# A change to a kernel

A Trainium2 kernel in raw Bass. Each change is traced through the code before it is run; then its result is given, and at the end why.

## The inputs

From the reference program:

~~~python
kernel_name = 'mk_cond_resid_d4_seqx_r4_8ca259'
~~~

The reference program's inputs, by name, type and shape:

~~~text
x: float32 [64, 64, 512]
itok_B_0_3: int32 [64]
itok_B_0_6: int32 [64]
itok_B_0_7: int32 [64]
itok_B_1_198: int32 [64]
L0_cond_W_base: float32 [512, 512]
L0_cond_Wt: float32 [512, 512]
L0_cond_A: float32 [4, 16, 512]
L0_cond_B_w: float32 [4, 512, 16]
L0_cond_Wp: float32 [512, 512]
L0_cond_scaling: float32 [4]
L1_cond_W: float32 [512, 512]
L1_cond_A: float32 [8, 16, 512]
L1_cond_Bm: float32 [8, 512, 16]
L1_cond_scalings: float32 [8]
L2_cond_weights: float32 [8, 64, 64]
L3_cond_weights: float32 [200, 64, 64]
~~~

## The kernel

This version passes the check below. Parts that the changes do not touch are left out, as marked.

~~~python
from contextlib import ExitStack
import concourse.bass as bass
from concourse import mybir
ALU = mybir.AluOpType
ACT = mybir.ActivationFunctionType
F32 = mybir.dt.float32
F32R = mybir.dt.float32r
I32 = mybir.dt.int32
PART = 128
BATCH = 64
SEQ = 64
D = 512
RANK = 16
# ... lines 14 to 17 left out
KC = D // PART
PAIRS = BATCH * SEQ // PART
QUAD = 4
QUADS = PAIRS // QUAD
W3_FIRST = 12
W3_TURN = 4
# ... lines 24 to 26 left out
ZR = 4 * RANK
W2J = E2 * SEQ // PART
def wait(eng, sem, value):
    if not isinstance(value, int) or value > 0:
        eng.wait_ge(sem, value)
def build(nc, x, e0_ids, e1_ids, e2_ids, e3_ids, w_base, w_t, a0, b0, w_p, s0, w1, a1, b1, s1, w2, w3, out):
    ctx = ExitStack()
    with ctx:
        def sb(name, shape, dt=F32, of=ctx):
            return of.enter_context(nc.sbuf_tensor(name, shape, dt))
        def sem(name):
            return ctx.enter_context(nc.semaphore(name))
        v_table = nc.dram_tensor("v_table", [EF * RANK + R1, D], F32, kind="Internal").ap()
        ident = sb("ident", [PART, PART])
        ident2 = sb("ident2", [PART, SEQ])
        blank = sb("blank", [PART, PART])
        owner = sb("owner", [PART, E1])
        ids = sb("ids", [PART, 4, BATCH], I32)
        ids_row = sb("ids_row", [1, 4, BATCH], I32)
        ids_f = sb("ids_f", [1, 4, BATCH], F32R)
        ones_row = sb("ones_row", [1, PART], F32R)
        one = sb("one", [1, PART])
        code_part = sb("code_part", [1, 3, BATCH], I32)
        ef_code = sb("ef_code", [1, PAIRS], I32)
        ef_code2 = sb("ef_code2", [1, PAIRS // 2], I32)
        g_code = sb("g_code", [1, QUADS], I32)
        lane = sb("lane", [PART, PAIRS], I32)
        lane64 = sb("lane64", [PART, PAIRS], I32)
        w3_rows = sb("w3_rows", [PART, PAIRS], I32)
# ... lines 56 to 58 left out
        ef_ids = sb("ef_ids", [PART, 3, BATCH])
        v_rows = sb("v_rows", [PART, 2, QUADS], I32)
        first = ExitStack()
        w1_sb = sb("w1_sb", [PART, KC, KC, PART], of=first)
        wp_sb = sb("wp_sb", [PART, KC, D], of=first)
        first.close()
        g01 = sb("g01", [PART, 2, KC, D], F32R)
        second = ExitStack()
# ... lines 67 to 76 stand in the diff
        yy = [sb(f"yy{u}", [PART, KC, 2, PART], F32R) for u in range(QUAD)]
        wb = sb("wb", [PART, 2, KC, D], F32R)
        g1 = sb("g1", [PART, 2, KC, D], F32R)
        a0_sb = sb("a0_sb", [R0, D])
        a1_sb = sb("a1_sb", [PART, D])
        b0_sb = sb("b0_sb", [PART, E0, KC, RANK])
        b1_sb = sb("b1_sb", [PART, E1, KC, RANK])
        s0_sb = sb("s0_sb", [PART, E0])
        s1_sb = sb("s1_sb", [PART, E1])
        w2_sb = sb("w2_sb", [PART, W2J, SEQ])
        b0_now = sb("b0_now", [PART, KC, E0, RANK])
        b1_by = sb("b1_by", [PART, KC, E1, RANK])
        a0T = sb("a0T", [PART, KC, R0])
        a1T = sb("a1T", [PART, 2, KC, R1], F32R)
        vu = sb("vu", [PART, D])
        v0T = sb("v0T", [PART, KC, 2, R0], F32R)
        gu1T = sb("gu1T", [PART, D])
        v1 = sb("v1", [PART, D])
        cross_sum = sb("cross_sum", [PART, R0])
        cross = sb("cross", [PART, 2, R0])
        v0g1_low = sb("v0g1_low", [R0, D])
        v0g1 = sb("v0g1", [PART, D])
        v_tab = sb("v_tab", [PART, E1 // 2, D])
        u_tab = sb("u_tab", [PART, KC, E0 + E1, RANK])
# ... lines 101 to 118 stand in the diff
        ident2_set = sem("ident2_set")
        ids_in, ids_f_set = sem("ids_in"), sem("ids_f_set")
        ids_spread, ids_set = sem("ids_spread"), sem("ids_set")
        a1_in = sem("a1_in")
        w1_in = [sem(f"w1_in{k}") for k in range(KC)]
        wb_in = [sem(f"wb_in{k}") for k in range(KC)]
        a0_in, wt_in = sem("a0_in"), sem("wt_in")
        wp_in = [sem(f"wp_in{h}") for h in range(2)]
        b0_in, b1_in, w2_in = sem("b0_in"), sem("b1_in"), sem("w2_in")
        w3_in = [sem(f"w3_in{n}") for n in range(3)]
        w3_more = sem("w3_more")
        w1_plus, wb_plus = sem("w1_plus"), sem("wb_plus")
        b_scaled = sem("b_scaled")
        w3_plus = sem("w3_plus")
        setup_ps = sem("setup_ps")
        setup_act = sem("setup_act")
        setup_dve = sem("setup_dve")
        table_out = sem("table_out")
        iota_set, code_step, code_set, rows_set = sem("iota_set"), sem("code_step"), sem("code_set"), sem("rows_set")
        v_rows_set = sem("v_rows_set")
        w2_placed = sem("w2_placed")
        p_done, p_set = sem("p_done"), sem("p_set")
        x_in = [sem(f"x_in{h}") for h in range(2)]
        y_done, yh_set, yl_set = sem("y_done"), sem("yh_set"), sem("yl_set")
        yf_set = sem("yf_set")
        u_placed = sem("u_placed")
        z_done, z_set = sem("z_done"), sem("z_set")
        v_in = sem("v_in")
        v_done = sem("v_done")
        o_done, o_set, o_set_dve = sem("o_done"), sem("o_set"), sem("o_set_dve")
        o_out = [sem(f"o_out{h}") for h in range(2)]
        x_rows = x.rearrange("(n b) s d -> n (b s) d", b=2).rearrange("n p d -> p n d")
        out_rows = out.rearrange("(n b) s d -> n (b s) d", b=2).rearrange("n p d -> p n d")
# ... lines 152 to 158 stand in the diff
                     "g01_0", "g01_1", "g01_2", "g01_3"]
# ... lines 160 to 172 stand in the diff
        def bank_of(name):
            return bank[ORDER[name]]
        block = ctx.enter_context(nc.Block())
        @block.sync
        def _(sp):
# ... lines 178 to 180 left out
            def load_wb(k):
                sp.dma_start(wb_sb[:, k, :], wb_rows[:, k, :]).then_inc(wb_in[k], 16)
            for k in range(KC):
                sp.dma_start(w1_sb[:, k, :, :], w1_rows[:, k, :, :]).then_inc(w1_in[k], 16)
                if k < 2:
                    load_wb(k)
            for h in range(2):
                sp.dma_start(wp_sb[:, 2 * h:2 * h + 2, :], wp_rows[:, 2 * h:2 * h + 2, :]).then_inc(wp_in[h], 16)
            load_wb(2)
            sp.dma_start(a1_sb[:, :], a1.rearrange("f r d -> (f r) d")).then_inc(a1_in, 16)
            sp.dma_start(a0_sb[:, :], a0.rearrange("e r d -> (e r) d")).then_inc(a0_in, 16)
            sp.dma_start(w2_sb[:, :, :], w2.rearrange("e (a j) d -> (e a) j d", j=W2J)).then_inc(w2_in, 16)
            sp.dma_start(s0_sb[:, :], s0.partition_broadcast(PART)).then_inc(b0_in, 16)
            sp.dma_start(b0_sb[:, :, :, :], b0.rearrange("e (p s) r -> p e s r", s=KC)).then_inc(b0_in, 16)
            sp.dma_start(wt_sb[:, :, :], w_t.rearrange("(c p) d -> p c d", p=PART)).then_inc(wt_in, 16)
# ... lines 196 to 207 stand in the diff
                sp.dma_start(out_rows[:, PAIRS - QUAD + u, :], o_sb[:, u, :]).then_inc(o_out[u // 2], 16)
            def store(i, h):
                sp.wait_ge(o_set, 2 * i + h + 1)
# ... lines 211 to 234 stand in the diff
                sp.wait_ge(o_out[h], 16 * (QUADS - 1) + 32)
        @block.gpsimd
        def _(pool):
            nc.gpsimd.memset(ident[:, :], 0.0).then_inc(ones_set, 1)
            nc.gpsimd.iota(lane[:, :], pattern=[[0, PAIRS]], base=0, channel_multiplier=1).then_inc(iota_set, 1)
# ... lines 240 to 243 left out
            nc.gpsimd.affine_select(out=owner[:, :], in_=owner[:, :], compare_op=ALU.is_ge, fill=0.0,
                                    base=0, pattern=[[-RANK, E1]], channel_multiplier=1).then_inc(ones_set, 1)
            pool.wait_ge(ones_set, 3)
            nc.gpsimd.affine_select(out=owner[:, :], in_=owner[:, :], compare_op=ALU.is_ge, fill=0.0,
                                    base=RANK - 1, pattern=[[RANK, E1]], channel_multiplier=-1).then_inc(ident_set, 1)
            def gather_w3(pairs):
                for j in pairs:
                    pool.indirect_dma_start(
                        out=w3_all[:, j, :], out_offset=None, in_=w3_flat,
                        in_offset=bass.IndirectOffsetOnAxis(ap=w3_rows[:, j:j + 1], axis=0)
                    ).then_inc(w3_in[min(j // QUAD, 2)] if j < W3_FIRST else w3_more, 16)
            def fetch_v(i):
                wait(pool, v_done, 2 * QUAD * i)
                for h in range(2):
                    pool.indirect_dma_start(
                        out=v_sel[:, h, :], out_offset=None, in_=v_table,
                        in_offset=bass.IndirectOffsetOnAxis(ap=v_rows[:, h, i:i + 1], axis=0)
                    ).then_inc(v_in, 16)
            def place_u(i, h):
                code = pool.value_load(ef_code2[0:1, bass.ds(QUAD // 2 * i + h, 1)], min_val=0, max_val=(E0 * E1) ** 4 - 1)
                for u in range(2):
                    for b in range(2):
# ... lines 266 to 272 stand in the diff
                pool.wait_ge(wb_in[k], 16)
                blk = wb_sb[:, k, PART * k:PART * k + PART]
                nc.gpsimd.tensor_tensor(blk, blk, ident[:, :], ALU.add).then_inc(wb_plus, 1)
# ... lines 276 to 282 left out
            gather_w3(range(0, 1))
            plus_wb(2)
            gather_w3(range(1, 5))
            plus_wb(3)
# ... lines 287 to 312 stand in the diff
                act.dma_start(ids_row[:, n, :], t.partition_broadcast(1)).then_inc(ids_in, 16)
            def read(name, dst, src):
                act.wait_ge(setup_ps, place[name] + 1)
                nc.scalar.activation(dst, src, ACT.Copy).then_inc(setup_act, 1)
            def high(dst, src):
                nc.scalar.activation(dst, src, ACT.Copy).then_inc(setup_act, 1)
# ... lines 319 to 333 left out
            read("vu", vu[:, :], bank_of("vu"))
# ... lines 335 to 338 left out
                 bank_of("v1").rearrange("p (s n) -> p s n", s=KC))
            act.wait_ge(setup_dve, DVE_DONE["vuT"])
            read("vuT", u_tab[:, :, 0:E0, :].rearrange("p k e r -> p k (e r)"), vuT[:, :, 1, :])
# ... lines 342 to 397 stand in the diff
        @block.vector
        def _(dve):
            def link(ins):
# ... lines 401 to 404 left out
            def find_w3_rows():
                dve.wait_ge(iota_set, 1)
                for b in range(2):
                    half = slice(SEQ * b, SEQ * b + SEQ)
                    link(nc.vector.tensor_scalar(lane64[half, :], lane[half, :], float(-SEQ * b), None, ALU.add))
                    last = nc.vector.scalar_tensor_tensor(
                        out=w3_rows[half, :], in0=ids[half, 3, :].rearrange("p (j b) -> p b j", b=2)[:, b],
                        scalar=float(SEQ), in1=lane64[half, :], op0=ALU.mult, op1=ALU.add)
# ... lines 413 to 415 left out
            def find_row_shift():
# ... lines 417 to 420 left out
                for g in range(4):
                    rows = slice(2 * RANK * g, 2 * RANK * g + 2 * RANK)
                    link(nc.vector.scalar_tensor_tensor(
                        out=row_shift[rows, :], in0=is_e[rows, :], scalar=float(RANK - EF * RANK), in1=lane[rows, 0:1],
# ... lines 425 to 427 left out
            def find_v_rows():
                dve.wait_ge(ids_set, 1)
# ... lines 430 to 434 left out
                for g in range(4):
                    rows = slice(2 * RANK * g, 2 * RANK * g + 2 * RANK)
                    step = 5 - 2 * (g % 2)
                    pick = ef_ids[rows, 2, :].rearrange("p (i c) -> p c i", i=QUADS)[:, g:g + step + 1:step]
                    nc.vector.scalar_tensor_tensor(
                        out=v_rows[rows, :, :], in0=pick, scalar=float(RANK),
                        in1=row_shift[rows, :].unsqueeze(2).to_broadcast([2 * RANK, 2, QUADS]),
                        op0=ALU.mult, op1=ALU.add).then_inc(v_rows_set, 1)
# ... lines 443 to 447 left out
            def read(name, dst, src, in1, op):
                dve.wait_ge(setup_ps, place[name] + 1)
                nc.vector.tensor_tensor(dst, src, in1, op).then_inc(setup_dve, 1)
            def low(dst, src, high, ready):
                dve.wait_ge(setup_act, ACT_DONE[ready])
                nc.vector.tensor_tensor(dst, src, high.bitcast(F32), ALU.subtract).then_inc(setup_dve, 1)
# ... lines 454 to 456 left out
            def low_wb(k):
                if k == 0:
                    dve.wait_ge(setup_dve, DVE_DONE["wb_high_0"])
                    nc.vector.tensor_tensor(wb[:, 1, 0, :], wb_sb[:, 0, :], wb[:, 0, 0, :].bitcast(F32),
                                            ALU.subtract).then_inc(setup_dve, 1)
# ... lines 462 to 467 left out
            nc.vector.tensor_copy(ones_row[:, :], one[:, :]).then_inc(ids_f_set, 1)
            dve.wait_ge(ident_set, 2)
            for b in range(2):
                half = slice(SEQ * b, SEQ * b + SEQ)
# ... lines 472 to 474 left out
            nc.vector.tensor_copy(wb[:, 0, 0, :], wb_sb[:, 0, :]).then_inc(setup_dve, 1)
            low_wb(0)
            low_g1(0)
            dve.wait_ge(ids_in, 64)
            nc.vector.tensor_copy(ids_f[:, :, :], ids_row[:, :, :]).then_inc(ids_f_set, 1)
# ... lines 480 to 486 stand in the diff
            link(nc.vector.scalar_tensor_tensor(out=code_part[:, 0, :], in0=ids_row[:, 1, :], scalar=float(E0),
                                                in1=ids_row[:, 0, :], op0=ALU.mult, op1=ALU.add))
            ef = code_part[:, 0, :].rearrange("p (j b) -> p b j", b=2)
# ... lines 490 to 495 left out
            for to in (code_part[:, 1, 0:BATCH // 2], code_part[:, 2, 0:BATCH // 4], g_code[:, :]):
                two = src.rearrange("p (j b) -> p b j", b=2)
                last = nc.vector.scalar_tensor_tensor(out=to, in0=two[:, 1], scalar=step_of, in1=two[:, 0],
                                                      op0=ALU.mult, op1=ALU.add)
                src, step_of = to, step_of * step_of
                if to.shape[1] > QUADS:
# ... lines 502 to 504 left out
            def copy(name, dst, src):
                dve.wait_ge(setup_ps, place[name] + 1)
                nc.vector.tensor_copy(dst, src).then_inc(setup_dve, 1)
# ... lines 508 to 514 left out
            w2_bank = bank_of("w2T")[0:SEQ, :].rearrange("p (j g a) -> p g a j", j=W2J, g=E2)
            eye = ident[0:SEQ, 0:SEQ].rearrange("p (a j) -> p a j", j=W2J).unsqueeze(1).to_broadcast([SEQ, E2, SEQ // W2J, W2J])
            for b in range(2):
# ... lines 518 to 532 stand in the diff
                    dve.wait_ge(w3_in[i], 16 * QUAD if i < 2 else 16 * (W3_FIRST - 2 * QUAD))
                else:
                    dve.wait_ge(w3_more, 16 * W3_TURN * (i - 2))
                if to is w3_now:
                    wait(dve, p_done, 2 * QUAD * i)
                nc.vector.tensor_tensor(to[:, :, :], w3_all[:, bass.ds(QUAD * i, QUAD), :], ident2[:, :].unsqueeze(1).to_broadcast([PART, QUAD, SEQ]),
                                        ALU.add).then_inc(w3_plus, 1)
            def load_g(i):
                return dve.value_load(g_code[0:1, bass.ds(i, 1)], min_val=0, max_val=E2 ** (2 * QUAD) - 1)
            def place_w2(i, to=w2_sel):
                if to is w2_sel:
                    wait(dve, p_done, 2 * QUAD * i)
                code = load_g(i)
                for u in range(QUAD):
                    for b in range(2):
                        g = (code >> (3 * (2 * u + b))) & (E2 - 1)
                        rows = slice(SEQ * b, SEQ * b + SEQ)
# ... lines 550 to 575 stand in the diff
            place_w2(1, w2_next)
            dve.wait_ge(setup_act, ACT_DONE["v0T"])
            vuT = bank_of("vuT").rearrange("p (k m r) -> p k m r", k=KC, m=2)
# ... lines 579 to 581 left out
            add_w3(0)
            copy("cross", cross_sum[:, :], bank_of("cross")[:, R0:2 * R0])
            dve.wait_ge(setup_dve, DVE_DONE["cross_lows"])
            read("cross", cross_sum[:, :], bank_of("cross")[:, 0:R0], cross_sum[:, :], ALU.add)
            dve.wait_ge(setup_dve, DVE_DONE["cross"])
            nc.vector.tensor_tensor(cross[:, 0, :], cross_sum[:, :], is_e[:, :].to_broadcast([PART, R0]),
                                    ALU.mult).then_inc(setup_dve, 1)
            dve.wait_ge(setup_dve, DVE_DONE["cross_even"])
            nc.vector.tensor_tensor(cross[:, 1, :], cross_sum[:, :], cross[:, 0, :],
                                    ALU.subtract).then_inc(setup_dve, 1)
            add_w3(1, w3_next)
# ... lines 593 to 610 stand in the diff
            turn(QUADS - 1, ahead=False, more=False)
            copy_out(QUADS - 1, 1)
        @block.tensor
        def _(pe):
            def free_bank(name):
                last = None
                for before in list(ORDER)[:place[name]]:
# ... lines 618 to 621 left out
                if last in DVE_DONE:
                    pe.wait_ge(setup_dve, DVE_DONE[last])
            def mm(dst, lhsT, rhs, start, stop):
                return nc.tensor.matmul(dst, lhsT, rhs, start=start, stop=stop)
            def gu1T_part(chunks):
                for k in chunks:
                    for a, b in ((0, 0), (0, 1), (1, 0)):
                        last = mm(bank_of("gu1T"), a1T[:, a, k, :], wb[:, b, k, :],
                                  k == 0 and a == b == 0, k == KC - 1 and a == 1)
                return last
            def flip(name, src, chunks, rows=PART):
                for k in range(chunks):
                    last = nc.tensor.transpose(bank_of(name)[:, rows * k:rows * k + rows],
                                               src[:, PART * k:PART * k + PART], ident[0:rows, 0:rows])
                last.then_inc(setup_ps, 1)
# ... lines 637 to 641 left out
            def g01_high():
                pe.wait_ge(setup_act, ACT_DONE["g1_0"])
                pe.wait_ge(setup_dve, DVE_DONE["wb_high_0"])
                for t in range(KC):
                    g01_part(0, t, ((0, 0),))
            def g01_step(k, blocks=range(KC)):
                pe.wait_ge(setup_dve, max(DVE_DONE[f"g1_{k}"], DVE_DONE[f"wb_low_{k}"]))
                for t in blocks:
                    last = g01_part(k, t, ((0, 1), (1, 0)) if k == 0 else ((0, 0), (0, 1), (1, 0)))
                    if k == KC - 1:
                        last.then_inc(setup_ps, 1)
            def keep_warm(count):
                for _ in range(count):
                    mm(o_ps[3][:, 0:SEQ], blank[:, :], blank[:, 0:SEQ], True, True)
# ... lines 656 to 658 left out
            def flip_w1(k):
# ... lines 660 to 663 left out
                last.then_inc(setup_ps, 1)
            flip_w1(0)
            keep_warm(6)
            g01_high()
# ... lines 668 to 674 stand in the diff
            pe.wait_ge(ids_set, 1)
            flip_w1(3)
            for s in range(KC):
# ... lines 678 to 683 left out
                last.then_inc(setup_ps, 1)
# ... lines 685 to 692 left out
            for n in range(W2J):
                last = nc.tensor.transpose(bank_of("w2T")[0:SEQ, PART * n:PART * n + PART],
                                           w2_sb[:, n, :], ident[:, :])
            last.then_inc(setup_ps, 1)
            g01_step(2)
            free_bank("vu")
            pe.wait_ge(b_scaled, 1)
            pe.wait_ge(setup_dve, DVE_DONE["a0T"])
            pe.wait_ge(setup_act, ACT_DONE["wpT_2"])
            pe.wait_ge(wt_in, 16)
            for s in range(KC):
                mm(bank_of("vu")[0:R0, :], b0_now[:, s, :, :].rearrange("p e r -> p (e r)"), wpT[:, s, :],
                   s == 0, s == KC - 1)
                last = mm(bank_of("vu")[R0:, :], a0T[:, s, :], wt_sb[:, s, :], s == 0, s == KC - 1)
            last.then_inc(setup_ps, 1)
            free_bank("gu1T")
            pe.wait_ge(setup_dve, max(DVE_DONE["a1T"], DVE_DONE["wb_low_1"]))
            gu1T_part(range(0, 2))
            free_bank("vuT")
            pe.wait_ge(setup_act, ACT_DONE["vu"])
            flip("vuT", vu, KC)
            pe.wait_ge(setup_dve, DVE_DONE["wb_low_3"])
            gu1T_part(range(2, KC)).then_inc(setup_ps, 1)
# ... lines 716 to 720 left out
            last.then_inc(setup_ps, 1)
            free_bank("cross")
            pe.wait_ge(setup_dve, DVE_DONE["vuT"])
            for k in range(KC):
                both = (0, v0T[:, k, :, :].rearrange("p h r -> p (h r)"), 2 * R0)
                high = (1, v0T[:, k, 0, :], R0)
                for a, rhs, n in ((high, both) if k == KC - 1 else (both, high)):
                    last = mm(bank_of("cross")[:, 0:n], a1T[:, a, k, :], rhs, k == 0 and a == 0, k == KC - 1 and a == 0)
            last.then_inc(setup_ps, 1)
            free_bank("gu1")
            pe.wait_ge(setup_act, ACT_DONE["gu1T"])
            flip("gu1", gu1T, KC)
# ... lines 733 to 750 stand in the diff
                            to = slice(SEQ * half, SEQ * half + SEQ)
                            col = D // 2 * (u % 2) + SEQ * k
# ... lines 753 to 831 stand in the diff
                both = (0, v0T[:, k, :, :].rearrange("p h r -> p (h r)"), PART)
                high = (1, v0T[:, k, 0, :], R0)
# ... lines 834 to 844 stand in the diff
            for g in range(E1 // 2):
# ... lines 846 to 857 stand in the diff
def kernel(**inputs):
    import numpy as _np
# ... lines 860 to 868 left out
    args.append(nc.dram_tensor("out_dram", (BATCH, SEQ, D), F32, kind="ExternalOutput").ap())
# ... lines 870 to 872 left out
~~~

## The check

Each version is built for the chip and then run in the instruction-level simulator with its race detector on. The run must end, and the outputs must be finite and agree with the reference within bounds. A version can fail by a data race, a semaphore race, a deadlock, NaN or inf, wrong values, a read of memory that it has not written, or a refusal by the build. The simulator fills memory that was never written with NaN and refuses most reads of bytes that still belong to an earlier tile. The race detector takes semaphore waits and drains, with what follows from them, as order. Queue order serves between TensorE's matmuls and transposes, except in the row-tile case below; on another engine it does not order a compute instruction's write after an earlier compute instruction's read, whatever the distance. It also counts as data races, when nothing orders them, two engines on one PSUM bank and 32-partition quadrant, reads included; two matmuls from different row tiles of one tiling mode into one bank and quadrant; and two Pool instructions in which different Q7 cores both read or both write the same 16 partitions, the cores being counted from each operand's start partition. A wait on an engine's compute instruction covers its earlier compute instructions. Most reads of SBUF or PSUM bytes last written under another tensor's name are refused, padding included.

## Change 1, to the kernel above

~~~diff
--- before.py
+++ after.py
@@ -67,10 +67,10 @@
         wb_sb = sb("wb_sb", [PART, KC, D], of=second)
         wt_sb = sb("wt_sb", [PART, KC, D], of=second)
         second.close()
-        u_sel = [sb(f"u_sel{n}", [PART, KC, 2, ZR // 2]) for n in range(2)]
+        u_sel = [sb(f"u_sel{n}", [PART, KC, 2, ZR // 2]) for n in range(QUAD)]
         v_sel = sb("v_sel", [PART, 2, D])
         o_sb = sb("o_sb", [PART, QUAD, D])
-        y_all = [sb(f"y_all{n}", [PART, KC, PART]) for n in range(2)]
+        y_all = [sb(f"y_all{n}", [PART, KC, PART]) for n in range(QUAD)]
         third = ExitStack()
         wpT = sb("wpT", [PART, KC, D], of=third)
         third.close()
@@ -101,18 +101,17 @@
         w2T = sb("w2T", [PART, E2, SEQ])
         w3_all = sb("w3_all", [PART, PAIRS, SEQ])
         p_now = sb("p_now", [PART, QUAD, SEQ])
+        p_next = sb("p_next", [PART, QUAD, SEQ])
         w2_sel = sb("w2_sel", [PART, QUAD, SEQ])
         w3_now = sb("w3_now", [PART, QUAD, SEQ])
         w2_next = sb("w2_next", [PART, QUAD, SEQ])
         w3_next = sb("w3_next", [PART, QUAD, SEQ])
         x_raw = sb("x_raw", [PART, QUAD, D])
         z = sb("z", [PART, 2, SEQ])
-        y_ps = ctx.enter_context(nc.psum_tensor("y_ps", [PART, 2, D], F32))
+        y_ps = ctx.enter_context(nc.psum_tensor("y_ps", [PART, QUAD, D], F32))
         o_ps = [ctx.enter_context(nc.psum_tensor(f"o_ps{n}", [PART, D], F32)) for n in range(QUAD)]
-        z_ps = ctx.enter_context(nc.psum_tensor("z_ps", [PART, D], F32))
-        p_ps = ctx.enter_context(nc.psum_tensor("p_ps", [PART, D], F32))
-        bank = [y_ps[:, 0, :], p_ps[:, :], y_ps[:, 1, :], o_ps[2][:, :],
-                o_ps[0][:, :], o_ps[1][:, :], z_ps[:, :], o_ps[3][:, :]]
+        bank = [y_ps[:, 0, :], y_ps[:, 1, :], y_ps[:, 2, :], o_ps[2][:, :],
+                o_ps[0][:, :], o_ps[1][:, :], y_ps[:, 3, :], o_ps[3][:, :]]
         ones_set = sem("ones_set")
         ident_set = sem("ident_set")
         blank_set = sem("blank_set")
@@ -152,7 +151,7 @@
         w3_flat = w3.rearrange("e c d -> (e c) d")
         ORDER = {"g1_0": 0, "g1_1": 1, "g1_2": 2, "g1_3": 6, "wpT_0": 0, "wpT_1": 1, "wpT_2": 2, "wpT_3": 6,
                  "a1T": 0, "a0T": 2, "w2T": 1, "vu": 6, "vuT": 0, "gu1T": 2, "v1": 1, "cross": 6,
-                 "gu1": 2, "v0g1": 6,
+                 "gu1": 2, "v0g1": 0,
                  "g01_0": 4, "g01_1": 5, "v_0": 1, "v_1": 2, "v_2": 0, "v_3": 6, "g01_2": 3, "g01_3": 7}
         ACT_STEPS = ["g1_0", "g1_1", "wb_high_1", "g1_2", "g1_3", "wpT_0", "wb_high_2", "wpT_2", "a1T", "wb_high_3",
                      "vu", "v0T", "gu1T", "v1", "vuT", "gu1", "v0g1", "v0g1_both",
@@ -160,13 +159,19 @@
         DVE_STEPS = ["wb_high_0", "wb_low_0", "g1_0", "g1_1", "wb_low_1", "g1_2", "g1_3",
                      "wpT_1", "wb_low_2", "wpT_3", "a0T", "a1T", "w2T_0", "w2T", "wb_low_3",
                      "vuT", "cross_lows", "cross", "cross_even", "cross_odd", "v0g1",
-                     "v_3", "v_2", "v_1", "v_0",
+                     "v_1", "v_3", "v_0", "v_2",
                      "g01_0", "g01_1", "g01_2", "g01_3"]
         ACT_DONE = {name: n + 1 for n, name in enumerate(ACT_STEPS)}
         DVE_DONE = {name: n + 1 for n, name in enumerate(DVE_STEPS)}
         place = {name: n for n, name in enumerate(ORDER)}
         def y_of(u):
-            return y_ps[:, :, D // 2 * (u % 2):D // 2 * (u % 2) + D // 2].rearrange("p b (k t) -> p b k t", k=KC)
+            at = D // 2 * (u % 2)
+            return y_ps[:, u // 2 * 2:u // 2 * 2 + 2, at:at + D // 2].rearrange("p b (k t) -> p b k t", k=KC)
+        def p_bank(i):
+            at = D // 2 if isinstance(i, int) and i == 1 else 0
+            return y_ps[:, 1, at:at + QUAD * SEQ]
+        def y_order(u):
+            return (u + 2) % QUAD + 1
         def z_rows(u, b):
             at = SEQ // 2 * (2 * (u % 2) + (b + u // 2) % 2)
             return slice(at, at + SEQ // 2)
@@ -196,12 +201,13 @@
             load_wb(3)
             sp.dma_start(s1_sb[:, :], s1.partition_broadcast(PART)).then_inc(b1_in, 16)
             sp.dma_start(b1_sb[:, :, :, :], b1.rearrange("e (p s) r -> p e s r", s=KC)).then_inc(b1_in, 16)
-            def load(i, h):
-                wait(sp, y_done, QUAD * (i - 1) + 2 * h + 2)
-                sp.dma_start(x_raw[:, 2 * h:2 * h + 2, :],
+            def load(i, h, to=x_raw):
+                if to is x_raw:
+                    wait(sp, y_done, QUAD * (i - 1) + QUAD - 2 * h if not isinstance(i, int) or i > 0 else 0)
+                sp.dma_start(to[:, 2 * h:2 * h + 2, :],
                              x_rows[:, bass.ds(QUAD * i + 2 * h, 2), :]).then_inc(x_in[h], 16)
             def store_last(u):
-                if u == 1:
+                if u % 2 == 1 and u < QUAD - 1:
                     sp.wait_ge(o_set_dve, 2 * (QUADS - 1) + 1)
                 else:
                     sp.wait_ge(o_set, 2 * (QUADS - 1) + (u + 1) // 2 + 1)
@@ -211,24 +217,29 @@
                 sp.wait_ge(o_set_dve, 2 * i + h + 1)
                 sp.dma_start(out_rows[:, bass.ds(QUAD * i + 2 * h, 2), :],
                              o_sb[:, 2 * h:2 * h + 2, :]).then_inc(o_out[h], 16)
-            for h in range(2):
+            for h in (1, 0):
                 load(0, h)
+            sp.wait_ge(setup_ps, place["vu"] + 1)
+            sp.wait_ge(setup_dve, DVE_DONE["wb_low_3"])
+            for h in (1, 0):
+                load(1, h, o_sb)
             sp.wait_ge(setup_act, ACT_DONE["v1"])
             sp.dma_start(v_table[EF * RANK:, :], v1[:, :]).then_inc(table_out, 16)
-            sp.wait_ge(setup_dve, DVE_DONE["v_0"])
+            sp.wait_ge(setup_dve, DVE_DONE["v_2"])
             sp.dma_start(v_table[0:EF * RANK, :].rearrange("(g p) d -> p g d", p=PART), v_tab[:, :, :]).then_inc(table_out, 16)
-            load(1, 0)
-            load(1, 1)
-            load(2, 0)
-            def turn(i, loads=2):
-                for h in range(2):
-                    store(i - 1, h)
-                    if loads > h:
-                        load(i + 1 + h, 1 - h)
+            for h in (1, 0):
+                load(2, h)
+            store(0, 0)
+            def turn(i, more=True):
+                store(i - 1, 1)
+                if more:
+                    for h in (1, 0):
+                        load(i + 2, h)
+                store(i, 0)
             with sp.Fori(1, QUADS - 2) as i:
                 turn(i)
-            turn(QUADS - 2, 1)
-            turn(QUADS - 1, 0)
+            turn(QUADS - 2, more=False)
+            store(QUADS - 2, 1)
             for u in range(QUAD):
                 store_last(u)
             for h in range(2):
@@ -266,7 +277,7 @@
                         at = 5 * (2 * u + b)
                         for part, e in ((0, (code >> at) & (E0 - 1)), (1, ((code >> (at + 2)) & (E1 - 1)) + E0)):
                             nc.gpsimd.tensor_copy(
-                                u_sel[u][:, :, b, RANK * part:RANK * part + RANK],
+                                u_sel[2 * h + u][:, :, b, RANK * part:RANK * part + RANK],
                                 u_tab[:, :, bass.ds(e, 1), :].rearrange("p k a r -> p k (a r)")
                             ).then_inc(u_placed, 1)
             def plus_wb(k):
@@ -287,26 +298,29 @@
             gather_w3(range(5, W3_FIRST - 1))
             pool.wait_ge(code_set, 1)
             pool.wait_ge(setup_act, ACT_DONE["gu1"])
-            place_u(0, 0)
+            for h in range(2):
+                place_u(0, h)
             gather_w3(range(W3_FIRST - 1, W3_FIRST))
-            for i in range(QUADS):
-                pool.wait_ge(z_done, 2 * i + 1)
-                place_u(i, 1)
-                pool.wait_ge(y_done, QUAD * i + 4)
-                if i == 0:
-                    pool.wait_ge(table_out, 32)
-                    pool.wait_ge(v_rows_set, 4)
-                fetch_v(i)
+            def gather_turn(i):
                 first = W3_FIRST + W3_TURN * i
                 if first < PAIRS:
                     wait(pool, w3_more, 16 * W3_TURN * i)
-                    gather_w3(range(first, first + 1))
-                if i < QUADS - 1:
-                    pool.wait_ge(z_done, 2 * i + 2)
-                    place_u(i + 1, 0)
-                    if first < PAIRS:
-                        pool.wait_ge(y_done, QUAD * (i + 1) + 2)
-                        gather_w3(range(first + 1, first + W3_TURN))
+                    gather_w3(range(first, first + W3_TURN))
+            pool.wait_ge(z_done, 1)
+            place_u(1, 0)
+            pool.wait_ge(y_done, 2 * QUAD)
+            pool.wait_ge(table_out, 32)
+            pool.wait_ge(v_rows_set, 4)
+            fetch_v(0)
+            gather_turn(0)
+            place_u(1, 1)
+            fetch_v(1)
+            for i in range(1, QUADS - 1):
+                pool.wait_ge(z_done, i + 1)
+                place_u(i + 1, 0)
+                fetch_v(i + 1)
+                gather_turn(i)
+                place_u(i + 1, 1)
         @block.scalar
         def _(act):
             for n, t in enumerate((e0_ids, e1_ids, e2_ids, e3_ids)):
@@ -342,56 +356,60 @@
             read("gu1", u_tab[:, :, E0:, :].rearrange("p k f r -> p k (f r)"),
                  bank_of("gu1").rearrange("p (k r) -> p k r", k=KC))
             def high_y(i, u):
-                act.wait_ge(yf_set, QUAD * i + u + 1)
+                act.wait_ge(yf_set, QUAD * i + y_order(u))
                 wait(act, o_done, QUAD * (i - 1) + u + 1)
-                nc.scalar.activation(yy[u][:, :, 0, :], y_all[u % 2][:, :, :], ACT.Copy).then_inc(yh_set, 1)
+                nc.scalar.activation(yy[u][:, :, 0, :], y_all[u][:, :, :], ACT.Copy).then_inc(yh_set, 1)
             def copy_p(i):
                 act.wait_ge(p_done, 2 * QUAD * (i + 1))
-                wait(act, y_done, QUAD * i)
-                nc.scalar.activation(p_now[:, :, :], p_ps[:, 0:QUAD * SEQ].rearrange("p (n d) -> p n d", d=SEQ),
+                to = p_next if isinstance(i, int) and i == 1 else p_now
+                if to is p_now:
+                    wait(act, y_done, QUAD * i)
+                nc.scalar.activation(to[:, :, :], p_bank(i).rearrange("p (n d) -> p n d", d=SEQ),
                                      ACT.Copy).then_inc(p_set, 1)
-            def copy_z(i, h):
-                act.wait_ge(z_done, 2 * i + h + 1)
+            def copy_z(i, bank):
+                act.wait_ge(z_done, i + 1)
                 wait(act, v_done, 2 * QUAD * i)
-                nc.scalar.activation(z[:, h, :], z_ps[:, 0:SEQ], ACT.Copy).then_inc(z_set, 1)
-            def copy_out(i, u):
-                act.wait_ge(v_done, 2 * QUAD * (i + 1))
+                nc.scalar.activation(z[:, :, :], bank[:, 0:2 * SEQ].rearrange("p (h t) -> p h t", h=2),
+                                     ACT.Copy).then_inc(z_set, 1)
+            def copy_out(i, u, by=None):
+                if by is None:
+                    act.wait_ge(o_done, QUAD * i + u + 1)
+                else:
+                    act.wait_ge(v_done, by)
                 wait(act, o_out[u // 2], 16 * i)
                 nc.scalar.activation(o_sb[:, u, :], o_ps[u][:, :], ACT.Copy).then_inc(o_set, 1)
-            def turn(i, first=False):
-                if not first:
-                    for u in (0, 2):
-                        copy_out(i - 1, u)
-                copy_z(i, 0)
-                copy_p(i + 1)
-                for u in range(2, QUAD):
-                    high_y(i, u)
-                copy_z(i, 1)
-                for u in range(2):
-                    high_y(i + 1, u)
-            copy_p(0)
+            def turn(i, more=True):
+                if more:
+                    copy_p(i + 1)
+                high_y(i, 3)
+                copy_z(i, o_ps[0] if more else y_ps[:, 0, :])
+                if more:
+                    high_y(i + 1, 0)
+                    copy_out(i, 0)
+                    high_y(i + 1, 1)
+                    copy_out(i, 2)
+                    high_y(i + 1, 2)
+            for i in range(2):
+                copy_p(i)
             read("v0g1", v0g1_low[:, :], bank_of("v0g1")[R0:, :])
             act.wait_ge(setup_dve, DVE_DONE["v0g1"])
             high(v0g1[R0:, :], v0g1[0:R0, :])
-            def read_g01(k):
+            for k in range(KC):
                 read(f"g01_{k}", g01[:, 0, k, :], bank_of(f"g01_{k}"))
-            high_y(0, 0)
-            for k in range(2):
-                read_g01(k)
-            high_y(0, 1)
-            for k in range(2, KC):
-                read_g01(k)
-            turn(0, first=True)
+            for u in range(2):
+                high_y(0, u)
+            copy_z(0, y_ps[:, 0, :])
+            for u in range(2, QUAD):
+                high_y(0, u)
+            for u in range(3):
+                high_y(1, u)
+            for u in (0, 2):
+                copy_out(0, u, by=2 * QUAD)
             with act.Fori(1, QUADS - 1) as i:
                 turn(i)
-            for u in (0, 2):
-                copy_out(QUADS - 2, u)
-            copy_z(QUADS - 1, 0)
-            for u in range(2, QUAD):
-                high_y(QUADS - 1, u)
-            copy_z(QUADS - 1, 1)
-            for u in (0, 2):
-                copy_out(QUADS - 1, u)
+            turn(QUADS - 1, more=False)
+            copy_out(QUADS - 1, 0, by=2 * QUAD * QUADS)
+            copy_out(QUADS - 1, 2)
             act.wait_ge(o_done, PAIRS)
             act.wait_ge(o_out[1], 16 * (QUADS - 1))
             nc.scalar.activation(o_sb[:, QUAD - 1, :], o_ps[QUAD - 1][:, :], ACT.Copy).then_inc(o_set, 1)
@@ -480,7 +498,7 @@
             low_g1(1)
             low_wb(1)
             dve.wait_ge(ids_spread, 1)
-            nc.vector.tensor_copy(ids[:, :, :].rearrange("p n b -> p (n b)"), z_ps[:, 0:4 * BATCH]).then_inc(ids_set, 1)
+            nc.vector.tensor_copy(ids[:, :, :].rearrange("p n b -> p (n b)"), y_ps[:, 3, 0:4 * BATCH]).then_inc(ids_set, 1)
             dve.wait_ge(ids_set, 1)
             find_w3_rows()
             low_g1(2)
@@ -518,15 +536,15 @@
                 read("w2T", w2T[SEQ * b:SEQ * b + SEQ, :, :].rearrange("p g (a j) -> p g a j", j=W2J), w2_bank, eye, ALU.add)
             low_wb(3)
             def copy_y(i, u):
-                dve.wait_ge(y_done, QUAD * i + u // 2 * 2 + 2)
-                wait(dve, z_done, 2 * i + u // 2)
-                wait(dve, yl_set, QUAD * i + u - 1)
-                nc.vector.tensor_copy(y_all[u % 2][:, :, :].rearrange("p k (b t) -> p b k t", b=2),
+                dve.wait_ge(y_done, QUAD * i + (2 if u >= 2 else QUAD))
+                wait(dve, z_done, i)
+                wait(dve, yl_set, QUAD * (i - 1) + u + 1)
+                nc.vector.tensor_copy(y_all[u][:, :, :].rearrange("p k (b t) -> p b k t", b=2),
                                       y_of(u)).then_inc(yf_set, 1)
             def low_y(i, u):
                 dve.wait_ge(yh_set, QUAD * i + u + 1)
                 wait(dve, o_done, QUAD * (i - 1) + u + 1)
-                nc.vector.tensor_tensor(yy[u][:, :, 1, :], y_all[u % 2][:, :, :],
+                nc.vector.tensor_tensor(yy[u][:, :, 1, :], y_all[u][:, :, :],
                                         yy[u][:, :, 0, :].bitcast(F32), ALU.subtract).then_inc(yl_set, 1)
             def add_w3(i, to=w3_now):
                 if isinstance(i, int) and i < 3:
@@ -550,26 +568,27 @@
                         nc.vector.tensor_copy(to[rows, u, :],
                                               w2T[rows, bass.ds(g, 1), :].rearrange("p a c -> p (a c)")
                                               ).then_inc(w2_placed, 1)
-            def copy_out(i, u):
-                dve.wait_ge(v_done, 2 * QUAD * (i + 1))
+            def copy_out(i, u, by=None):
+                if by is None:
+                    dve.wait_ge(o_done, QUAD * i + u + 1)
+                else:
+                    dve.wait_ge(v_done, by)
                 wait(dve, o_out[u // 2], 16 * i)
                 nc.vector.tensor_copy(o_sb[:, u, :], o_ps[u][:, :]).then_inc(o_set_dve, 1)
-            def pass_y(i, h):
-                for u in range(2 * h, 2 * h + 2):
-                    copy_y(i, u)
-                for u in range(2 * h, 2 * h + 2):
-                    low_y(i, u)
-            def turn(i, first=False, ahead=True, more=True):
-                if not first:
-                    for u in (1, 3):
-                        copy_out(i - 1, u)
-                pass_y(i, 1)
+            def turn(i, ahead=True, more=True):
+                copy_out(i - 1, 3)
+                low_y(i, 3)
+                if more:
+                    for u in (2, 3, 0, 1):
+                        copy_y(i + 1, u)
                 if ahead:
                     place_w2(i + 2)
+                    add_w3(i + 2)
                 if more:
-                    pass_y(i + 1, 0)
-                if ahead:
-                    add_w3(i + 2)
+                    low_y(i + 1, 0)
+                    copy_out(i, 1)
+                    low_y(i + 1, 1)
+                    low_y(i + 1, 2)
             dve.wait_ge(setup_dve, DVE_DONE["w2T"])
             dve.wait_ge(code_set, 1)
             place_w2(0)
@@ -593,18 +612,26 @@
             find_v_rows()
             dve.wait_ge(setup_act, ACT_DONE["v0g1"])
             read("v0g1", v0g1[0:R0, :], bank_of("v0g1")[0:R0, :], v0g1_low[:, :], ALU.add)
-            for u in range(2):
-                copy_y(0, u)
-            low_y(0, 0)
             dve.wait_ge(setup_act, ACT_DONE["v0g1_both"])
-            for g in (3, 2, 1, 0):
+            for g in (1, 3, 0, 2):
                 read(f"v_{g}", v_tab[:, g, :], bank_of(f"v_{g}"), v0g1[:, :], ALU.add)
             def low_g01(t):
                 read_low(f"g01_{t}", g01[:, 1, t, :], bank_of(f"g01_{t}"), g01[:, 0, t, :])
-            for k in range(KC):
+            for u in (2, 3, 0, 1):
+                copy_y(0, u)
+            low_g01(0)
+            low_y(0, 0)
+            for k in range(1, KC):
                 low_g01(k)
-            low_y(0, 1)
-            turn(0, first=True)
+            for u in range(1, QUAD):
+                low_y(0, u)
+            for u in (2, 3, 0, 1):
+                copy_y(1, u)
+            place_w2(2)
+            add_w3(2)
+            for u in range(3):
+                low_y(1, u)
+            copy_out(0, 1, by=2 * QUAD)
             with dve.Fori(1, QUADS - 2) as i:
                 turn(i)
             turn(QUADS - 2, ahead=False)
@@ -668,7 +695,7 @@
             flip_w1(1)
             g01_step(0)
             pe.wait_ge(ids_f_set, 2)
-            mm(z_ps[:, 0:4 * BATCH], ones_row[:, :], ids_f[:, :, :].rearrange("p n b -> p (n b)"),
+            mm(y_ps[:, 3, 0:4 * BATCH], ones_row[:, :], ids_f[:, :, :].rearrange("p n b -> p (n b)"),
                True, True).then_inc(ids_spread, 1)
             flip_w1(2)
             g01_step(1)
@@ -733,18 +760,17 @@
             def token_ready(i):
                 pe.wait_ge(w2_placed, 2 * QUAD * (i + 1))
                 pe.wait_ge(w3_plus, i + 1)
-                wait(pe, p_set, i)
             def token_mix(i):
                 w2_of, w3_of = (w2_next, w3_next) if isinstance(i, int) and i == 1 else (w2_sel, w3_now)
                 for u in range(QUAD):
                     for b in range(2):
                         rows = slice(SEQ * b, SEQ * b + SEQ)
-                        mm(p_ps[rows, SEQ * u:SEQ * u + SEQ], w2_of[rows, u, :], w3_of[rows, u, :],
+                        mm(p_bank(i)[rows, SEQ * u:SEQ * u + SEQ], w2_of[rows, u, :], w3_of[rows, u, :],
                            True, True).then_inc(p_done, 1)
             def mix_ready(i, h):
                 pe.wait_ge(x_in[h], 16 * (i + 1))
                 pe.wait_ge(p_set, i + 1)
-            def mix(h):
+            def mix(h, x_of=x_raw, p_of=p_now):
                 for u in range(2 * h, 2 * h + 2):
                     for k in range(KC):
                         for half in range(2):
@@ -753,79 +779,60 @@
                             d = PART * k + SEQ * half
                             for b in range(2):
                                 rows = slice(SEQ * b, SEQ * b + SEQ)
-                                last = mm(y_ps[to, b, col:col + SEQ], x_raw[rows, u, d:d + SEQ], p_now[rows, u, :],
+                                last = mm(y_ps[to, 2 * h + b, col:col + SEQ], x_of[rows, u, d:d + SEQ], p_of[rows, u, :],
                                           True, True)
                     last.then_inc(y_done, 1)
-            def bank_free(i, u):
-                wait(pe, o_set if u % 2 == 0 else o_set_dve, 2 * (i - 1) + u // 2 + 1)
-            def apply(i, u, ready=None, first=False, behind_v=False):
-                if not behind_v:
-                    bank_free(i, u)
+            def apply(i, u, first=False, behind_v=False):
                 pe.wait_ge(yl_set, QUAD * i + u + 1)
                 for k in range(KC):
                     if first:
                         pe.wait_ge(setup_dve, DVE_DONE[f"g01_{k}"])
                     mm(o_ps[u][:, :], yy[u][:, k, 0, :], g01[:, 0, k, :], k == 0 and not behind_v, False)
                     mm(o_ps[u][:, :], yy[u][:, k, 0, :], g01[:, 1, k, :], False, False)
-                    if k == KC - 1 and ready is not None:
-                        ready()
                     last = mm(o_ps[u][:, :], yy[u][:, k, 1, :], g01[:, 0, k, :], False, behind_v and k == KC - 1)
                 last.then_inc(o_done, 1)
-            def close_ready(i, h):
-                pe.wait_ge(z_set, 2 * i + h + 1)
+            def v_ready(i):
+                pe.wait_ge(z_set, i + 1)
                 pe.wait_ge(v_in, 16 * 2 * (i + 1))
-            def close(last=False):
+                wait(pe, o_set, 2 * i)
+                wait(pe, o_set_dve, 2 * i)
+            def add_v(opened):
                 for u in range(QUAD):
-                    opens = last and u == QUAD - 1
                     for b in range(2):
                         rows, to = z_rows(u, b), slice(SEQ * b, SEQ * b + SEQ)
                         mm(o_ps[u][to, :], z[rows, u // 2, :], v_sel[rows, u // 2, :],
-                           opens, not opens).then_inc(v_done, 1)
-            def reduce_ready(i, h):
-                pe.wait_ge(yf_set, QUAD * i + 2 * h + 2)
-                pe.wait_ge(u_placed, 4 * (QUAD * i + 2 * h + 2))
-                wait(pe, z_set, 2 * i + h)
-            def reduce(h):
+                           u >= opened, u < opened).then_inc(v_done, 1)
+            def reduce_ready(i):
+                pe.wait_ge(yf_set, QUAD * i + QUAD)
+                pe.wait_ge(u_placed, 4 * QUAD * (i + 1))
+            def reduce(bank, h, ready=None):
                 for k in range(KC):
+                    if k == KC - 1 and ready is not None:
+                        ready()
                     for u in range(2 * h, 2 * h + 2):
                         for b in range(2):
-                            done = mm(z_ps[z_rows(u, b), 0:SEQ], u_sel[u % 2][:, k, b, :],
-                                      y_all[u % 2][:, k, SEQ * b:SEQ * b + SEQ], k == 0, k == KC - 1)
-                done.then_inc(z_done, 1)
-            def turn(i, first=False, last=False):
-                reduce_ready(i, 0)
-                mix_ready(i, 1)
-                if not last:
-                    token_ready(i + 1)
-                reduce(0)
-                if first:
-                    pe.wait_ge(setup_dve, DVE_DONE["v_1"])
+                            done = mm(bank[z_rows(u, b), SEQ * h:SEQ * h + SEQ], u_sel[u][:, k, b, :],
+                                      y_all[u][:, k, SEQ * b:SEQ * b + SEQ], k == 0, k == KC - 1)
+                return done
+            def turn(i):
+                token_ready(i + 1)
+                reduce_ready(i)
+                for h in range(2):
+                    pe.wait_ge(x_in[h], 16 * (i + 2))
+                pe.wait_ge(o_set, 2 * i - 1)
+                reduce(o_ps[0], 0)
+                token_mix(i + 1)
+                reduce(o_ps[0], 1, lambda: pe.wait_ge(p_set, i + 2)).then_inc(z_done, 1)
                 mix(1)
-                if first:
-                    pe.wait_ge(setup_dve, DVE_DONE["v_0"])
-                if not last:
-                    token_mix(i + 1)
-                apply(i, 0, first=first)
-                apply(i, 1)
-                reduce_ready(i, 1)
-                if not last:
-                    mix_ready(i + 1, 0)
-                reduce(1)
-                if last:
-                    def v_ready():
-                        bank_free(i, QUAD - 1)
-                        close_ready(i, 1)
-                    apply(i, 2, v_ready)
-                    close(last=True)
-                    apply(i, 3, behind_v=True)
-                else:
-                    mix(0)
-                    apply(i, 2)
-                    apply(i, 3, lambda: close_ready(i, 1))
-                    close()
+                mix(0)
+                v_ready(i)
+                add_v(0)
+                for u in range(QUAD):
+                    apply(i, u, behind_v=True)
             pe.wait_ge(setup_act, ACT_DONE["v1"])
-            token_ready(0)
-            token_mix(0)
+            for i in range(2):
+                token_ready(i)
+                token_mix(i)
             free_bank("v0g1")
             pe.wait_ge(setup_dve, DVE_DONE["g1_3"])
             for k in range(KC):
@@ -834,11 +841,9 @@
                 for b, lhsT, n in ((high, both) if k == KC - 1 else (both, high)):
                     last = mm(bank_of("v0g1")[0:n, :], lhsT, g1[:, b, k, :], k == 0 and b == 0, k == KC - 1 and b == 0)
             last.then_inc(setup_ps, 1)
+            g01_step(3, range(0, 2))
             pe.wait_ge(setup_act, ACT_DONE["gu1"])
-            mix_ready(0, 0)
-            mix(0)
-            g01_step(3, range(0, 2))
-            pe.wait_ge(yf_set, 2)
+            pe.wait_ge(p_set, 2)
             pe.wait_ge(setup_dve, DVE_DONE["cross_odd"])
             for g in range(E1 // 2):
                 free_bank(f"v_{g}")
@@ -846,12 +851,38 @@
                 rows = slice(2 * RANK * g, 2 * RANK * g + 2 * RANK)
                 mm(bank_of(f"v_{g}"), cross[rows, :, :].rearrange("p f r -> p (f r)"), v1[rows, :],
                    True, True).then_inc(setup_ps, 1)
-            g01_step(3, range(2, KC))
+            g01_step(3, range(2, 3))
+            mix_ready(0, 1)
             pe.wait_ge(setup_dve, DVE_DONE["v_3"])
-            turn(0, first=True)
+            mix(1)
+            mix_ready(0, 0)
+            pe.wait_ge(setup_dve, DVE_DONE["v_2"])
+            mix(0)
+            g01_step(3, range(3, KC))
+            reduce_ready(0)
+            reduce(y_ps[:, 0, :], 0)
+            reduce(y_ps[:, 0, :], 1).then_inc(z_done, 1)
+            mix_ready(1, 1)
+            mix(1, o_sb, p_next)
+            mix_ready(1, 0)
+            pe.wait_ge(z_set, 1)
+            mix(0, o_sb, p_next)
+            for u in range(3):
+                apply(0, u, first=True)
+            v_ready(0)
+            add_v(3)
+            apply(0, 3, behind_v=True)
             with pe.Fori(1, QUADS - 1) as i:
                 turn(i)
-            turn(QUADS - 1, last=True)
+            reduce_ready(QUADS - 1)
+            reduce(y_ps[:, 0, :], 0)
+            reduce(y_ps[:, 0, :], 1).then_inc(z_done, 1)
+            pe.wait_ge(o_set, 2 * (QUADS - 1))
+            apply(QUADS - 1, 0)
+            v_ready(QUADS - 1)
+            add_v(1)
+            for u in range(1, QUAD):
+                apply(QUADS - 1, u, behind_v=True)
 _INS = ['x', 'itok_B_0_3', 'itok_B_0_6', 'itok_B_0_7', 'itok_B_1_198',
         'L0_cond_W_base', 'L0_cond_Wt', 'L0_cond_A', 'L0_cond_B_w', 'L0_cond_Wp', 'L0_cond_scaling',
         'L1_cond_W', 'L1_cond_A', 'L1_cond_Bm', 'L1_cond_scalings', 'L2_cond_weights', 'L3_cond_weights']
~~~

### Trace

1. Hunks in order.
- SBUF: `u_sel` and `y_all` grow to four buffers each, and `p_next` is added.
- PSUM: `y_ps` becomes four banks. `z_ps` and `p_ps` go, and `bank[1]`, `bank[2]`, `bank[6]` become `y_ps` banks 1, 2, 3.
- `v0g1` moves to bank 0, and the DVE order of the `v_g` becomes 1, 3, 0, 2.
- New helpers: `p_bank` (bank 1, columns 0:256, or 256:512 for static i = 1) and `y_order`.
- SP: quad 1 of x is loaded into `o_sb`. Loads and stores are reordered on `x_in`, `o_out`.
- Pool: `place_u`, `fetch_v` and gathers are regrouped behind `z_done`, `y_done`, `v_done`.
- ACT: one `copy_z` per quad, `p_next` for quad 1, new `copy_out` waits.
- DVE: ids are read from `y_ps[:, 3]`, and the `copy_y`, `low_y`, `add_w3` order changes.
- PE: `token_ready` loses `wait(pe, p_set, i)`. `reduce` targets `o_ps[0]` or `y_ps[:, 0]`. V rows open the o groups. Two token mixes run in the prologue.

2. Space. PSUM holds 4 + 4 = 8 banks, which fits. SBUF grows by 2 KiB (`u_sel`), 4 KiB (`y_all`) and 1 KiB (`p_next`). The printed names sum to about 160 KiB of roughly 208, so the growth fits.

3. Overlays. `wb_sb` and `wt_sb` take 8 KiB each. Above them now lie `u_sel` (4 KiB), `v_sel` (4 KiB), then `o_sb` exactly over `wt_sb`. Can `load(1, h, o_sb)` overwrite `wt_sb` too early? Its last printed reader is the `vu` matmul, and SP waits `setup_ps >= place["vu"] + 1`. `u_sel` over `wb_sb` follows `ACT_DONE["gu1"]`, which follows the PE wait on `wb_low_3`. Both are ordered.

4. Setup banks. `v0g1` in bank 0 follows `vuT` through `free_bank`. `v_2` in bank 0 follows the `v0g1` reads. `mix(1)` of quad 0 writes banks 2 and 3 after `DVE_DONE["v_3"]`, which covers v_1 and v_3. `mix(0)` writes banks 0 and 1 after `v_2`, which covers v_0. These agree with the new DVE order.

5. Prologue token mixes. PE runs:
`for i in range(2): token_ready(i); token_mix(i)`.
For i = 0 it writes `y_ps[:, 1, 0:256]` on both partition halves, so p_done = 8. For i = 1 it writes `y_ps[:, 1, 256:512]` on both halves, so p_done = 16. `token_ready(1)` waits only `w2_placed >= 16` and `w3_plus >= 2`.
ACT runs `copy_p(0)`: `act.wait_ge(p_done, 8)`, then a read of `p_bank(0)`, which is bank 1 columns 0:256, all 128 partitions.
Does anything order that read against the eight matmuls of `token_mix(1)`? A wait on p_done 8 covers only `token_mix(0)`. The PE wait on p_set was removed from `token_ready`, and `p_set >= 2` comes only later, before the v_g matmuls. The DVE producers `place_w2(1, w2_next)` and `add_w3(1, w3_next)` show no wait on p_set. The columns are disjoint, but bank and quadrants are the same. The Trainium skill's PSUM page says a TensorE write and a ScalarE read in one bank and quadrant collide even at disjoint columns. The pair is unordered: a bank conflict.

6. Could an earlier ACT wait cover it? Before `copy_p(0)` ACT waits on `gu1`, whose flip PE issues before both token mixes. It says nothing about `token_mix(1)`. The suspicion stands.

7. x semaphores. SP issues `load(0, 1)` and `load(0, 0)`, then waits on `vu` and `wb_low_3` only, then issues `load(1, h, o_sb)` on the same `x_in[h]`. Neither wait depends on quad 0's x. PE later waits `x_in[1] >= 16` in `mix_ready(0, 1)`, and increments of both loads can meet it. The Trainium skill's DMA page warns that two DMAs in flight on one semaphore can pass a wait early. The old `load(1, 0)` stood behind y_done 2, so this is a second fault, a semaphore race, met by a PE wait later than step 5.

8. Steady turn, i = 3. `reduce_ready(3)` waits yf_set 16, so DVE has left all y banks. `token_mix(4)` then writes bank 1, and `p_set >= 5` precedes `mix`. `reduce` into `o_ps[0]` waits o_set 5, which is `copy_out(2, 0)`. `add_v(0)` waits z_set 4, v_in 128, o_set 6 and o_set_dve 6. The h = 1 start clears bits only after the h = 0 sums are complete. Ordered.

9. Counts. y_done is 4i + 2 after `mix(1)` and 4i + 4 after `mix(0)`, and `copy_y` matches. `y_order` gives 3, 4, 1, 2 for u = 0..3, which fits the copy order 2, 3, 0, 1. `place_u` gives 16 increments a quad, matching `4 * QUAD * (i + 1)`.

10. Ends. SP preloads quad 2 and its loop i = 1..5 loads quads 3 to 7. Stores cover 0 to 6, then `store_last`. `copy_out(0, u)` overwrites the x in `o_sb` only after v_done 8, issued behind `mix(0, o_sb, p_next)`. PE, Pool, DVE and ACT show no waiting cycle.

11. Weighing. The bank-1 conflict between `token_mix(1)` and `copy_p(0)` is unordered on every schedule, and is met before PE reaches its first x_in wait. The x_in semaphore race ranks second. The forecast is a data race by PSUM bank conflict.

Verdict before the run: it fails with a data race (chance of passing: 6 in 100).

### Result

The version failed with a data race.

~~~text
PsumBankConflict: PSUM bank conflict (core 0): PE WRITE(y_ps) and the earlier Activation READ(y_ps) both use PSUM bank 1, partitions 0-31, and nothing orders them: the earlier instruction is Activation instruction #21 and engine PE is only synchronized with Activation instructions through #18.
Prior Instruction I-2053 : ACT Activation wait:S[p_done]>=8 out=[dt.float32@p_now_set:[[256, 128], [1, 256]]] in=[dt.float32@y_ps_set+512:[[2048, 128], [1, 256]], 0, 1, 0] func=ActivationFunctionType.Copy  update:S[p_set]++1
Current Instruction I-3123 :  PE Matmult wait:S[w3_plus]>=2 out=[dt.float32@y_ps_set+768:[[2048, 64], [1, 64]]] in=[dt.float32@w3_next_set:[[256, 64], [1, 64]], dt.float32@w2_next_set:[[256, 64], [1, 64]]] start_tensor_calc=True stop_tensor_calc=True tile_size=(64, 64) tile_position=(0, 0)  update:S[p_done]++1
~~~

## Trying a fix

Step 5 found this: PE I-3123 is `token_mix(1)` writing bank 1 behind `w3_plus` >= 2, while Activation I-2053 is `copy_p(0)`, instruction #21, and PE is synchronized only through #18. `token_ready` needs its `p_set` wait back. Step 7's `x_in` race needs a wait before each quad 1 load.

~~~diff
--- before.py
+++ after.py
@@ -223,4 +223,5 @@
             sp.wait_ge(setup_dve, DVE_DONE["wb_low_3"])
             for h in (1, 0):
+                sp.wait_ge(x_in[h], 16)
                 load(1, h, o_sb)
             sp.wait_ge(setup_act, ACT_DONE["v1"])
@@ -761,4 +762,5 @@
                 pe.wait_ge(w2_placed, 2 * QUAD * (i + 1))
                 pe.wait_ge(w3_plus, i + 1)
+                wait(pe, p_set, i)
             def token_mix(i):
                 w2_of, w3_of = (w2_next, w3_next) if isinstance(i, int) and i == 1 else (w2_sel, w3_now)
~~~

`token_mix(1)` now follows `copy_p(0)`, which needs only `p_done` 8 and setup already issued, so no cycle arises. In the turns `p_set` has reached i + 1 already. Each quad 1 load now increments `x_in[h]` only after the 16 that PE counts, and SP waits only for loads already issued. The overlays, banks and later counts recount cleanly; the main risk is a fault resting on left-out lines that the first one hid. Chance of passing: 85 in 100.

The patched version passed the check.

The run confirms that the race reported in bank 1 is gone and that nothing it hid fails the check; the patched version was not run on a chip. The patch cures the fault. It gives up the second mix running while `copy_p(0)` is pending, and each quad 1 load in flight beside quad 0's load on the same `x_in[h]`. The `x_in` wait was not tested alone, so its need is not proven by a run. Inside the turns the restored wait is already met.

## Why change 1 failed

The deciding rule is in the check's text and on the Trainium skill's PSUM page: two engines may not access one PSUM bank and quadrant unordered, disjoint columns included. Before the change, the `p_set` wait in `mix_ready(0, 0)`, repeated by `wait(pe, p_set, i)` in `token_ready`, held the second mix behind the copy of the first; the change moved that mix into the prologue, ahead of every other `p_set` wait, and dropped the one in `token_ready`.

A chip would be exposed too. The PSUM page reports measured collisions between a TensorE write and a ScalarE read in one bank and quadrant, with an error status and mostly wrong read data. Whether the two overlap in time on a given run was not tested.

The trace in hindsight. The forecast was right. Step 5 decided it, naming the read, the write, the count of 8 and the removed wait. Step 6 rightly found that the earlier `gu1` wait does not cover `token_mix(1)`.

The first result settles the bank-1 doubt only. Step 7's second fault, two loads counted on one `x_in[h]` ahead of a PE wait for 16, was not reached. The code supports it: the quad 1 increments were ordered neither after that PE wait nor after the increments it counted. The patched version does not have it, since SP waits for `x_in[h]` to reach 16 before each quad 1 load.

To carry over. When a change puts two producer batches into different columns of one PSUM bank and quadrant and drops the wait between them, check that the other engine's read of the first batch waits for both batches, or that the second batch waits for that read.
